# A change to a kernel

A Trainium2 kernel in Tile. Each change is traced through the code before it is run; then its result is given, and at the end why.

## The inputs

The reference program's inputs, by name, type and shape:

~~~text
x: float32 [3125, 256]
src: int32 [50000]
dst: int32 [50000]
edge_attr_2: float32 [50000, 2]
L0_gnn_W_forward: float32 [64, 256]
L0_gnn_W_reverse: float32 [64, 256]
L0_gnn_attn_forward: float32 [1, 4, 64]
L0_mix_Wq: float32 [4, 256, 256]
L0_mix_Wk: float32 [4, 256, 256]
L0_mix_Wv: float32 [4, 256, 256]
L0_mix_Wo: float32 [4, 256, 256]
L0_mix_bo: float32 [4, 256]
L0_mix_ln1_g: float32 [4, 256]
L0_mix_ln1_b: float32 [4, 256]
L0_mix_W1: float32 [4, 256, 1024]
L0_mix_b1: float32 [4, 1024]
L0_mix_W2: float32 [4, 1024, 256]
L0_mix_b2: float32 [4, 256]
L0_mix_ln2_g: float32 [4, 256]
L0_mix_ln2_b: float32 [4, 256]
L0_ffn_gate_w: float32 [256, 8]
L0_ffn_gate_b: float32 [8]
L0_ffn_W1: float32 [8, 256, 512]
L0_ffn_b1: float32 [8, 512]
L0_ffn_W2: float32 [8, 512, 256]
L0_ffn_b2: float32 [8, 256]
L1_gnn_weight: float32 [512, 256]
L1_gnn_bias: float32 [256]
L1_mix_w_qkv: float32 [256, 768]
L1_mix_b_qkv: float32 [768]
L1_mix_kln_g: float32 [32]
L1_mix_kln_b: float32 [32]
L1_mix_vln_g: float32 [32]
L1_mix_vln_b: float32 [32]
L1_mix_w1: float32 [256, 256]
L1_mix_b1: float32 [256]
L1_mix_w2: float32 [256, 256]
L1_mix_b2: float32 [256]
L1_ffn_Wr: float32 [256, 8]
L1_ffn_br: float32 [8]
L1_ffn_W1: float32 [8, 256, 256]
L1_ffn_b1: float32 [8, 256]
L1_ffn_g1: float32 [8, 256]
L1_ffn_be1: float32 [8, 256]
L1_ffn_m1: float32 [8, 256]
L1_ffn_v1: float32 [8, 256]
L1_ffn_W2: float32 [8, 256, 256]
L1_ffn_b2: float32 [8, 256]
L1_ffn_g2: float32 [8, 256]
L1_ffn_be2: float32 [8, 256]
L1_ffn_m2: float32 [8, 256]
L1_ffn_v2: float32 [8, 256]
L1_ffn_Wo: float32 [8, 256, 256]
L1_ffn_bo: float32 [8, 256]
~~~

## The kernel

This version passes the check below. Parts that the changes do not touch are left out, as marked.

~~~python
from contextlib import ExitStack, contextmanager
import concourse.bass as bass
import concourse.tile as tile
from concourse import mybir
from concourse.masks import make_identity
from concourse._compat import with_exitstack
F32 = mybir.dt.float32
I32 = mybir.dt.int32
AF = mybir.ActivationFunctionType
ALU = mybir.AluOpType
AX = mybir.AxisListType
N, E, D = 3125, 50000, 256
P = 125
NT = N // P
# ... lines 15 to 17 left out
FF = 1024
NF = FF // 128
NE = 8
EH = 512
# ... lines 22 to 46 left out
def bc(ap, axis, n):
    a = ap.unsqueeze(axis)
    shape = list(a.shape)
    shape[axis] = n
    return a.to_broadcast(shape)
Q = 128
LAST = N - (NT - 1) * Q
NPAD = NT * Q
QB = 108
# ... lines 56 to 62 left out
ME = 256
HB = EH // 128
MT = (2 * N + NE * (ME - 1)) // ME
ST = -(-N // ME) * ME
# ... lines 67 to 117 left out
    X = pre.tile([Q, NT, D], F32, name="X", tag="X")
    nc.gpsimd.memset(X[:, NT - 1, :], 0.0)
    for t0, n in TG:
# ... lines 121 to 125 left out
def node_dma(eng, sb, dr, t0, n, store=False):
    m = n if t0 + n < NT else n - 1
    parts = []
    if m:
        parts.append((sb[:, 0:m, :], dr[t0 * Q:(t0 + m) * Q, :].rearrange("(t p) c -> p t c", p=Q)))
    if m < n:
        parts.append((sb[0:LAST, m, :], dr[(NT - 1) * Q:N, :]))
    for a, b in parts:
        if store:
            eng.dma_start(b, a)
        else:
            eng.dma_start(a, b)
@with_exitstack
def fast_path(ctx: ExitStack, tc: tile.TileContext, i, out, ident, flag, X):
    nc = tc.nc
    const = ctx.enter_context(tc.tile_pool(name="fconst", bufs=1))
    psum = ctx.enter_context(tc.tile_pool(name="fpsum", bufs=1, space=bass.MemoryType.PSUM))
    dram = ctx.enter_context(tc.tile_pool(name="fdram", bufs=1, space=bass.MemoryType.DRAM))
    stat = ctx.enter_context(tc.tile_pool(name="fstat", bufs=3))
    def ps(kind, shape):
        return psum.tile(shape, F32, name=kind, tag=kind, bufs=2)
    iota = const.tile([Q, Q], F32, name="iota", tag="iota")
    nc.gpsimd.iota(iota, pattern=[[1, Q]], base=0, channel_multiplier=0, allow_small_or_imprecise_dtypes=True)
# ... lines 149 to 151 left out
    earlier = const.tile([Q, Q], F32, name="earlier", tag="earlier")
    nc.gpsimd.memset(earlier, 1.0)
    nc.gpsimd.affine_select(out=earlier, in_=earlier, compare_op=ALU.is_gt, fill=0.0, base=0,
                            pattern=[[1, Q]], channel_multiplier=-1)
    below = const.tile([Q, NE, NE], F32, name="below", tag="below")
    nc.gpsimd.memset(below, 1.0)
    nc.gpsimd.affine_select(out=below, in_=below, compare_op=ALU.is_gt, fill=0.0, base=0,
                            pattern=[[1, NE], [-1, NE]], channel_multiplier=0)
# ... lines 160 to 165 left out
    src1 = const.tile([Q, NS], I32, name="src1", tag="src1")
    tq = const.tile([Q, QB], F32, name="tq", tag="tq")
# ... lines 168 to 174 left out
    def row_load(pool, name, a=0, n=None, **kw):
        lo, hi = _ROWS[name]
        lo += a
        n = hi - lo if n is None else n
        t = pool.tile([Q, n], F32, name=f"r_{name}", tag=f"r_{name}", **kw)
        nc.scalar.dma_start(t, i["rows"][:, lo:lo + n].to_broadcast([Q, n]))
        return t
    def rows(t):
        return LAST if t == NT - 1 else Q
    def width(t0, n):
        return (n - 1) * Q + rows(t0 + n - 1)
    def ln_stats(x, n):
        mv = stat.tile([Q, 5, 2], F32, name="mv", tag="mv")
        for t in range(n):
            st = stat.tile([Q, 6], F32, name="st", tag="st", bufs=4)
            nc.vector.bn_stats(st, x[:, t, :])
            nc.vector.bn_aggr(mv[:, t, :], st)
        rs = stat.tile([Q, 5], F32, name="rs", tag="rs")
        nc.scalar.activation(rs[:, 0:n], mv[:, 0:n, 1], AF.Sqrt, bias=eps5)
        nc.vector.reciprocal(rs[:, 0:n], rs[:, 0:n])
        return mv, rs
    def normed(dst, x, mv, rs, j):
        nc.vector.tensor_scalar(dst, x, mv[:, j, 0:1], rs[:, j:j + 1], op0=ALU.subtract, op1=ALU.mult)
# ... lines 198 to 205 left out
    def gather(dst, tab, idx, b):
        nc.gpsimd.indirect_dma_start(
            out=dst, out_offset=None, in_=tab[:, :],
            in_offset=bass.IndirectOffsetOnAxis(ap=idx[:, b:b + 1], axis=0))
    def one_hot(pool, b, n, tag="oh", bufs=2):
        oh = pool.tile([Q, 4, Q], F32, name="oh", tag=tag, bufs=bufs)
        nc.vector.tensor_tensor(oh[:, 0:n, :], bc(iota, 1, n), bc(tq[:, b:b + n], 2, Q), ALU.is_equal)
# ... lines 213 to 217 left out
    def queued():
        with ExitStack() as s:
            for eng in (nc.vector, nc.scalar, nc.tensor):
                last = next((x for x in reversed(nc.cur_bb.bb.instructions) if x.engine == eng.engine), None)
                if last is not None:
                    s.enter_context(tc.issue_after(last))
            yield
    def softmax_of(pool, lg):
        n = lg.shape[1]
        m = pool.tile([Q, n], F32, name="sm_m", tag="sm_m", bufs=2)
        nc.vector.tensor_reduce(m, lg, AX.X, ALU.max)
        nc.vector.tensor_tensor(lg, lg, bc(m, 2, NE), ALU.subtract)
        nc.scalar.activation(lg, lg, AF.Exp)
        s = pool.tile([Q, n], F32, name="sm_s", tag="sm_s", bufs=2)
        nc.vector.tensor_reduce(s, lg, AX.X, ALU.add)
# ... lines 233 to 235 left out
    def add_biases(pool, t0, n, cw, bt, tag="cwT", bufs=2):
# ... lines 237 to 246 left out
    def add_expert(py, cw, t):
        r = rows(t)
        nc.vector.scalar_tensor_tensor(X[0:r, t, :], py, cw, X[0:r, t, :], op0=ALU.mult, op1=ALU.add)
    slot = const.tile([Q, 2, NT], I32, name="slot", tag="slot")
    gate = const.tile([Q, 2, NT], F32, name="gate", tag="gate")
    used = const.tile([Q, NE], F32, name="used", tag="used")
    nc.gpsimd.iota(used, pattern=[[ST, NE]], base=0, channel_multiplier=0, allow_small_or_imprecise_dtypes=True)
# ... lines 254 to 261 stand in the diff
    g0tab = dram.tile([NPAD, C4], F32, name="g0tab", tag="g0tab")
    with ExitStack() as l0:
        wp = l0.enter_context(tc.tile_pool(name="w0", bufs=1))
        g0 = l0.enter_context(tc.tile_pool(name="g0", bufs=1))
        rowQ = g0.tile([Q, PB], I32, name="rowQ", tag="rowQ")
        cnt = g0.tile([Q, QB], F32, name="cnt", tag="cnt")
        mv1, rs1, mv2, rs2 = (g0.tile([Q, NT] + ([2] if k % 2 == 0 else []), F32, name=f"ln{k}", tag=f"ln{k}")
                              for k in range(4))
        nc.vector.memset(mv1, 0.0)
        table = dram.tile([NPAD, 136], F32, name="table", tag="table")
# ... lines 272 to 278 stand in the diff
        RC = 3
        RQ, RP = RC * CH // 4, RC * CH // 8
        FIRST, DONE = 0.0733, 0.81
        held = {}
        def read_edges(g, part):
            if g * RC >= NCH:
                return
            if part == 0:
                es = g0.tile([Q, RP, 24], F32, name="es", tag="es", bufs=3)
                srcI = g0.tile([Q, 4 * RQ], I32, name="srcI", tag="srcI", bufs=3)
                nil = g0.tile([Q, 4 * RQ], F32, name="nil", tag="nil", bufs=3)
# ... lines 290 to 293 left out
            at = g0.tile([Q, n], I32, name="at", tag="at", bufs=2)
# ... lines 295 to 297 left out
        def sort_edges(g):
            if g * RC >= NCH:
                return
            es, srcI, nil, _ = held[g * RC]
            a = g * RQ
            n = bc(cnt[:, a:a + RQ:2], 2, 12)
            sh = g0.tile([Q, 2, RP, 12], F32, name="sh", tag="vs", bufs=2)
            for k in range(1, 4):
                nc.vector.scalar_tensor_tensor(sh[:, min(k, 2) - 1], n, float(k), es[:, :, 3 * k:3 * k + 12],
                                               op0=ALU.is_equal, op1=ALU.mult)
                if k > 1:
                    nc.vector.tensor_tensor(sh[:, 0], sh[:, 0], sh[:, 1], ALU.add)
            nc.vector.scalar_tensor_tensor(es[:, :, 12:24], n, 4.0, es[:, :, 12:24], op0=ALU.is_ge, op1=ALU.mult)
# ... lines 311 to 313 left out
            own = g0.tile([Q, RQ, 4], F32, name="own", tag="own")
            nc.vector.tensor_tensor(own, bc(cnt[:, a:a + RQ], 2, 4), bc(iota[:, 0:4], 1, RQ), ALU.is_gt)
            own = own.rearrange("p b j -> p (b j)")
            nc.vector.tensor_scalar(nil, own, -1.0, 1e30, op0=ALU.add, op1=ALU.mult)
            nc.vector.scalar_tensor_tensor(own, src, -float(NPAD), own, op0=ALU.add, op1=ALU.mult)
            nc.vector.tensor_scalar(src1[:, 4 * a:4 * (a + RQ)], own, float(NPAD), None, op0=ALU.add)
        def quads_of_edges():
            def tmp(name, shape, dt=F32, tag="", p=Q):
                many = {"gt": 4, "acc0": 4, "oh": 2, "vs": 2}.get(tag, 1)
                return g0.tile([p] + shape, dt, name=name, tag=tag, bufs=many)
            P1 = Q - 3
            W = E // P1
            bI = tmp("bI", [RB], I32, tag="m0", p=1)
            nc.scalar.dma_start(bI, i["dst"].rearrange("(o b j) -> o b j", o=1, j=RE)[:, :, 0])
            dI = tmp("dI", [W + 1], I32, tag="gt", p=P1)
            nc.gpsimd.memset(dI[:, W:W + 1], NPAD)
# ... lines 330 to 332 left out
            sI = tmp("sI", [W], I32, tag="gt", p=P1)
# ... lines 334 to 340 left out
            for k in range(8):
                a = k * SEGM
                if k:
                    nc.gpsimd.dma_start(etab[a:a + 3 * W - 3 * k].rearrange("(p j) -> p j", p=1), ef[0:1, 3 * k:3 * W])
                    a += 3 * W - 3 * k
                q = 1 if k else 0
                nc.gpsimd.dma_start(etab[a:a + 3 * W * (P1 - q)].rearrange("(p j) -> p j", j=3 * W), ef[q:P1, :])
# ... lines 348 to 354 stand in the diff
            pb = ps("seg", [Q, RB])
            nc.tensor.matmul(pb, ones[0:1, :], bF, start=True, stop=True)
            bB = tmp("bB", [RB], tag="m0")
            nc.vector.tensor_copy(bB, pb)
            dF = tmp("dF", [W + 1], tag="gt", p=P1)
            nc.vector.tensor_copy(dF, dI)
            up = tmp("up", [W], tag="gt", p=P1)
            nc.vector.tensor_tensor(up, dF[:, 1:W + 1], dF[:, 0:W], ALU.is_ge)
            nc.vector.tensor_reduce(oks[0:P1, 1:2], up, AX.X, ALU.min)
            nid = tmp("nid", [NT], tag="h1")
            nc.gpsimd.iota(nid, pattern=[[Q, NT]], base=0, channel_multiplier=1, allow_small_or_imprecise_dtypes=True)
            nidI = tmp("nidI", [NT], I32, tag="h11")
            nc.gpsimd.iota(nidI, pattern=[[Q, NT]], base=0, channel_multiplier=1)
            lim = tmp("lim", [2, NT], tag="h2")
            for q, (a, z) in enumerate(SEEK):
                nc.gpsimd.memset(lim[:, 0, q:q + 1], float(a))
                nc.gpsimd.memset(lim[:, 1, q:q + 1], float(z - 1 if z < RB else z))
# ... lines 372 to 378 left out
            nc.vector.tensor_reduce(nb[:, 1:NT], low, AX.X, ALU.add)
            nc.vector.tensor_reduce(nb[:, 0:1], low0, AX.X, ALU.add)
# ... lines 381 to 383 left out
            nc.vector.tensor_tensor(good, nb, lim[:, 0, :], ALU.is_ge)
            nc.vector.tensor_tensor(lim[:, 1, :], nb, lim[:, 1, :], ALU.is_le)
            nc.vector.tensor_tensor(good, good, lim[:, 1, :], ALU.mult)
            nc.vector.tensor_reduce(oks[:, 0:1], good, AX.X, ALU.min)
            nc.vector.tensor_scalar(nb, nb, -1.0, 0.0, op0=ALU.add, op1=ALU.max)
            nbI = tmp("nbI", [NT], I32, tag="h5")
            drow = i["dst"].rearrange("(b j) -> b j", j=RE)
            got = []
            for k, (a, z) in enumerate(((0, 13), (13, 19), (19, NT))):
# ... lines 393 to 395 left out
                g = tmp("got", [z - a, RE], I32, tag="gt" if k else "vals0")
# ... lines 397 to 401 left out
            nc.gpsimd.memset(EC[:, NT:NT + 1], float(E))
            for a, g in got:
                z = a + g.shape[1]
                nc.vector.tensor_tensor(g, g, bc(nidI[:, a:z], 2, RE), ALU.is_lt)
                nc.vector.tensor_reduce(EC[:, a:z], g, AX.X, ALU.add)
            nc.vector.scalar_tensor_tensor(EC[:, 0:NT], nb, float(RE), EC[:, 0:NT], op0=ALU.mult, op1=ALU.add)
# ... lines 408 to 421 left out
            nc.vector.tensor_tensor(deg, mk[:, :, 3], EC[:, 0:NT], ALU.subtract)
# ... lines 423 to 425 left out
            nqI = tmp("nqI", [NT], I32, tag="h5")
# ... lines 427 to 437 left out
            nc.vector.tensor_scalar(oks[:, 2:3], tot[:, NT:NT + 1], float(QB * Q), None, op0=ALU.is_le)
            has = tmp("has", [NT], tag="h10")
            nc.vector.tensor_scalar(nid, nid, float(QB * Q), None, op0=ALU.add)
            nc.vector.tensor_scalar(has, nq, 0.5, None, op0=ALU.is_gt)
            to = tmp("to", [NT], tag="h2")
# ... lines 443 to 446 left out
            toI = tmp("toI", [NT], I32, tag="h5")
            for q in range(NT):
# ... lines 449 to 453 left out
                put = nc.gpsimd.indirect_dma_start(
# ... lines 455 to 489 left out
            eI = tmp("eI", [2, PB], I32, tag="acc0")
# ... lines 491 to 495 left out
            nc.vector.scalar_tensor_tensor(eF[:, 0, :], eF[:, 1, :], float(SEG), eF[:, 0, :], op0=ALU.mult, op1=ALU.add)
            nc.vector.tensor_copy(rowQ, eF[:, 0, :])
            tI = tmp("tI", [2, PB], I32, tag="acc0")
# ... lines 499 to 506 left out
            for w, (a, z, lo, hi) in enumerate(WINS):
                nc.gpsimd.memset(bk[:, 0, a // 2:z // 2 + 1], float(lo * Q))
                nc.gpsimd.memset(bk[:, 1, a // 2:z // 2 + 1], float((hi + 1) * Q))
# ... lines 510 to 512 left out
            nc.vector.tensor_tensor(chk[:, 0, :], ends[:, 0, :], bk[:, 0, :], ALU.is_ge)
            nc.vector.tensor_tensor(chk[:, 1, :], ends[:, 1, :], bk[:, 1, :], ALU.is_lt)
            nc.vector.tensor_reduce(oks[:, 3:4], chk.rearrange("p a b -> p (a b)"), AX.X, ALU.min)
            nc.vector.tensor_tensor(ends, ends, bc(bk[:, 0, :], 1, 2), ALU.subtract)
            le = tmp("le", [len(WINS), 2], tag="gt")
            for w0, w1, n in _runs([(z - a + 1) // 2 for a, z, _, _ in WINS]):
                a, z = WINS[w0][0] // 2, WINS[w1 - 1][1] // 2 + 1
                nc.vector.tensor_copy(le[:, w0:w1, 0], ends[:, 0, a:z:n])
                nc.vector.tensor_copy(le[:, w0:w1, 1], ends[:, 1, a + n - 1:z:n])
            wide = tmp("wide", [len(WINS)], tag="h2")
            nc.vector.tensor_tensor(wide, le[:, :, 1], le[:, :, 0], ALU.subtract)
            nc.vector.tensor_scalar(wide, wide, float(Q - 1), None, op0=ALU.is_le)
            nc.vector.tensor_reduce(oks[:, 4:5], wide, AX.X, ALU.min)
            rc = tmp("rc", [NC], tag="h5")
            nc.gpsimd.iota(rc, pattern=[[Q, NC]], base=0, channel_multiplier=1, allow_small_or_imprecise_dtypes=True)
            for k in range(NC):
                nc.vector.tensor_scalar(wide, le[:, :, 0], rc[:, k:k + 1], None, op0=ALU.is_le)
                nc.vector.scalar_tensor_tensor(mask[:, k, :], le[:, :, 1], rc[:, k:k + 1], wide, op0=ALU.is_ge,
                                               op1=ALU.mult)
            ok = tmp("ok", [1], tag="h6")
            nc.vector.tensor_reduce(ok, oks, AX.X, ALU.min)
# ... lines 534 to 536 left out
            nc.vector.tensor_reduce(ok1, pt, AX.X, ALU.min)
# ... lines 538 to 540 left out
        with ExitStack() as s:
            tmp = s.enter_context(tc.tile_pool(name="t0", bufs=1))
# ... lines 543 to 555 left out
            for t0, n in TG:
                mv, rs = ln_stats(X[:, t0:t0 + n, :], n)
                v = mv1[:, t0:t0 + n, 1]
                nc.vector.tensor_tensor(v, mv[:, 0:n, 1], rs[:, 0:n], ALU.mult)
                nc.vector.tensor_tensor(v, v, rs[:, 0:n], ALU.mult)
                tb = tmp.tile([Q, 5, 136], F32, name="tb", tag="tb", bufs=2)
                for j in range(n):
                    x = X[:, t0 + j, :]
                    normed(x, x, mv, rs, j)
# ... lines 565 to 567 left out
                    pm = ps("mm", [Q, 136])
                    product(pm, [xt[:, k, :] for k in range(KC)],
                            [wcat[:, k].rearrange("p a b -> p (a b)") for k in range(KC)])
                    nc.scalar.copy(tb[:, j, :], pm)
                nc.sync.dma_start(table[t0 * Q:(t0 + n) * Q, :].rearrange("(t p) c -> p t c", p=Q), tb[:, 0:n, :])
# ... lines 573 to 585 stand in the diff
            n, k = CH, 8
            q0, q1 = b0 // 4, b1 // 4
            es, _, nil, first = held[c]
            e3 = es.rearrange("p b (j f) -> p (b j) f", f=3)
            m = m2[c % 2]
            for h0 in range(b0, b1, 8):
                gt = gts.pop(h0)
                nc.vector.tensor_tensor(gt[:, 0:k].rearrange("p j (s c) -> p j s c", s=2),
                                        gt[:, 0:k].rearrange("p j (s c) -> p j s c", s=2),
                                        bc(e3[:, h0 - first:h0 - first + k, 1:3], 3, 68), ALU.mult)
# ... lines 596 to 599 left out
            nc.vector.tensor_tensor(sc, sc, bc(nil[:, b0 - first:b1 - first], 2, 4), ALU.add)
            cm = g0.tile([Q, 4], F32, name="cm", tag="cm", bufs=2)
            nc.vector.tensor_reduce(cm, sc.rearrange("p j h -> p h j"), AX.X, ALU.max)
# ... lines 603 to 605 left out
            m4 = g0.tile([4, 1], F32, name="m4", tag="m4", bufs=2)
            nc.vector.tensor_reduce(m4, pt, AX.X, ALU.max)
            dg = g0.tile([4, 4], F32, name="dg", tag="dg", bufs=2)
# ... lines 609 to 613 left out
            if c:
                nc.vector.tensor_tensor(Mall[:, c, :], pb, Mall[:, c - 1, :], ALU.max)
                R = g0.tile([Q, 4], F32, name="R", tag="R", bufs=2)
                nc.vector.tensor_tensor(R, Mall[:, c - 1, :], Mall[:, c, :], ALU.subtract)
# ... lines 618 to 620 left out
            w = g0.tile([Q, CH, 4], F32, name="w", tag="w", bufs=2)
            nc.vector.tensor_tensor(w[:, 0:n], sc, bc(Mall[:, c, :], 1, n), ALU.subtract)
            nc.scalar.activation(w[:, 0:n], w[:, 0:n], AF.Exp)
            yield
            oh = one_hot(g0, q0, q1 - q0)
            for h0 in range(b0, b1, 8):
                v = g0.tile([Q, 8, C4], F32, name="vals", tag="vals0")
# ... lines 628 to 633 left out
                vs = g0.tile([Q, 2, C4], F32, name="vs", tag="vs", bufs=2)
                nc.vector.tensor_tensor(vs, v4[:, :, 0, :], v4[:, :, 1, :], ALU.add)
                yield
                for b in range(h0 // 4, h0 // 4 + 2):
# ... lines 638 to 643 left out
                    if b == z:
                        to_buckets(w_, open_seg.pop(w_), c, R, z == WINS[w_][1])
                yield
        def to_buckets(w, sg, c, R, ends):
            for q, mask in shares(w):
                if q not in open_acc:
                    open_acc[q] = (g0.tile([Q, C4], F32, name="acc0", tag="acc0", bufs=4), c)
                    ac = open_acc[q][0]
                    if mask is None:
# ... lines 653 to 655 left out
                else:
# ... lines 657 to 661 left out
                    if mask is None:
# ... lines 663 to 665 left out
                if ends and w == OF_BUCKET[q][-1]:
                    nc.sync.dma_start(g0tab[q * Q:(q + 1) * Q, :], open_acc.pop(q)[0])
# ... lines 668 to 670 left out
        def fetch(c, half):
            if c < NCH:
                h0 = c * CH + 8 * half
                gt = g0.tile([Q, 8, 136], F32, name="gt", tag="gt", bufs=4)
                _, srcI, _, first = held[c]
# ... lines 676 to 698 left out
        def mixer():
            deviations(mv1, rs1, 0, NT)
            begun = None
            for l in range(L):
# ... lines 703 to 707 left out
                w1 = wp.tile([Q, KC, FF], F32, name="w1", tag="w1")
                nc.sync.dma_start(w1, i["W1"][l].rearrange("(k p) c -> p k c", p=Q))
                w2 = wp.tile([Q, NF, D], F32, name="w2", tag="w2")
                nc.sync.dma_start(w2, i["W2"][l].rearrange("(k p) c -> p k c", p=Q))
                bo = row_load(wp, "bo", l * D, D)
                b2 = row_load(wp, "b2", l * D, D)
# ... lines 714 to 878 left out
        class Keys:
# ... lines 880 to 884 left out
            def rows(self, z):
                for t in range(self.done, min(z, NT)):
                    while self.normal < min(t + 3, NT):
                        normal(self.hn[:, self.normal, 0:D], self.normal, mv1, rs1)
                        self.normal += 1
                    pt = transposed(self.hn[:, t, 0:D])
                    for k in range(KC):
                        nc.scalar.activation(hT[:, k, t, :], pt[:, k, :], AF.Identity,
                                             bias=col("ln1_b", self.l * KC + k), scale=col("ln1_g", self.l * KC + k))
                    self.done = t + 1
        class Forward:
            def __init__(self, l, chunks, w1, w2, b2):
                self.l, self.chunks, self.b2 = l, chunks, b2
            def rows(self, c, j):
                t, l = self.chunks[c][0] + j, self.l
                h = work.tile([Q, D], F32, name="h2", tag="h", bufs=3)
                normal(h, t, mv2, rs2)
                pt = transposed(h)
                for k in range(KC):
                    nc.scalar.activation(hT[:, k, t, :], pt[:, k, :], AF.Identity,
                                         bias=col("ln2_b", l * KC + k), scale=col("ln2_g", l * KC + k))
                nc.vector.tensor_tensor(X[:, t, :], X[:, t, :], self.b2, ALU.add)
        def edges():
# ... lines 908 to 917 left out
            for k in range(2):
                m2.append(g0.tile([Q, CH, 69], F32, name=f"m{k}", tag=f"m{k}"))
# ... lines 920 to 929 left out
            for c in range(NCH):
                for j, _ in enumerate(chunk(c)):
# ... lines 932 to 940 left out
        wt = g0.tile([Q, KC, NE], F32, name="wt", tag="wt")
        nc.sync.dma_start(wt, i["gate_w"].rearrange("(k p) e -> p k e", p=Q))
        gb = row_load(g0, "gate_b")
        FA = g0.tile([Q, NCH, 4], F32, name="FA", tag="FA")
        def end_of_edges():
            for _ in todo:
                pass
            nc.vector.tensor_tensor(FA, Mall, bc(Mall[:, NCH - 1, :], 1, NCH), ALU.subtract)
            nc.scalar.activation(FA, FA, AF.Exp)
        def fold(t0, n):
            xs = X[:, t0:t0 + n, :]
            x0 = g0.tile([Q, 4, D], F32, name="x0", tag="gt", bufs=4)
            if t0 + n == NT:
                nc.vector.memset(x0[:, n - 1, :], 0.0)
            node_dma(nc.sync, x0[:, 0:n, :], i["x"], t0, n)
            ac = g0.tile([Q, 4, C4], F32, name="ac", tag="gt", bufs=4)
# ... lines 957 to 959 left out
            nc.vector.tensor_tensor(xs, xs, x0[:, 0:n, :], ALU.add)
            a4 = ac[:, 0:n, :].rearrange("p j (h f) -> p j h f", f=65)
            F = g0.tile([Q, 4, 4], F32, name="F", tag="F", bufs=2)
            for j in range(n):
                nc.vector.tensor_copy(F[:, j, :], FA[:, closed[t0 + j], :])
            den = g0.tile([Q, 4, 4], F32, name="den", tag="den", bufs=2)[:, 0:n]
# ... lines 966 to 970 left out
            x4 = xs.rearrange("p j (h f) -> p j h f", f=64)
            nc.vector.tensor_tensor(x4, x4, a4[:, :, :, 0:64], ALU.add)
            yield
        def dispatch(t0, n):
# ... lines 975 to 984 stand in the diff
                hx = work.tile([Q, KC, Q], F32, name="hx", tag="qT")
                nc.scalar.copy(hx, pt)
                yield
                product(pg[:, j, :], [hx[:, k, :] for k in range(KC)], [wt[:, k, :] for k in range(KC)])
            def small(name):
                return g0.tile([Q, 4, NE], F32, name=name, tag=name, bufs=2)[:, 0:n, :]
            lg = small("lg")
            nc.vector.tensor_tensor(lg, pg, bc(gb, 1, n), ALU.add)
            ov = g0.tile([Q, 2, 4, NE, NE], F32, name="over", tag="gt", bufs=4)
            over, more = ov[:, 0, 0:n], ov[:, 1, 0:n]
            nc.vector.tensor_tensor(over, bc(lg, 2, NE), bc(lg, 3, NE), ALU.is_equal)
# ... lines 996 to 1000 left out
            nc.vector.tensor_reduce(took, over, AX.X, ALU.add)
            nc.vector.tensor_scalar(took, took, 1.5, None, op0=ALU.is_lt)
            yield
            if t0 + n == NT:
                nc.gpsimd.affine_select(out=took[:, n - 1, :], in_=took[:, n - 1, :], compare_op=ALU.is_gt, fill=0.0,
                                        base=LAST, pattern=[[0, NE]], channel_multiplier=-1)
# ... lines 1007 to 1015 left out
            sf = slotF[:, :, t0:t0 + n]
            sel = small("sel")
            nc.vector.scalar_tensor_tensor(sel, took, -BIG, at, op0=ALU.mult, op1=ALU.add)
            nc.vector.tensor_reduce(sf[:, 0, :], sel, AX.X, ALU.min)
            nc.vector.tensor_scalar(sf[:, 0, :], sf[:, 0, :], BIG, None, op0=ALU.add)
# ... lines 1021 to 1026 stand in the diff
                    put = nc.gpsimd.indirect_dma_start(
                        out=tok[:, :], out_offset=bass.IndirectOffsetOnAxis(ap=slot[0:r, k, t0 + j:t0 + j + 1], axis=0),
                        in_=hd[0:r, j, :], in_offset=None)
                    tc.add_to_no_dep_group("tok", put.ins)
                    tc.declare_no_dep(put.ins, group="tok", reason="no two tokens have the same row of an expert")
            yield
            softmax_of(g0, lg)
            cw = small("cw")
            nc.vector.tensor_tensor(cw, took, lg, ALU.mult)
            for k in range(2):
                nc.vector.tensor_tensor(sel, at, bc(sf[:, k, :], 2, NE), ALU.is_equal)
                nc.vector.tensor_tensor(sel, sel, cw, ALU.mult)
                nc.vector.tensor_reduce(gate[:, k, t0:t0 + n], sel, AX.X, ALU.add)
            yield
        done, due, todo, late, cleared = 0.0, 0.0, edges(), [], 0
        for step in mixer():
# ... lines 1043 to 1046 left out
            if late:
                for _ in range(2 if len(late) > 1 else 1):
                    with queued():
                        if late and next(late[0], 0) == 0:
                            late.pop(0)
            while due is not None and done >= due:
                with queued():
                    due = next(todo, (0, None))[1]
        for rest in late:
            for _ in rest:
# ... lines 1057 to 1065 left out
    def layer1_weights():
# ... lines 1067 to 1083 left out
        for k in range(KC + 1):
            v = (w["qkv"][:, k, D:3 * D] if k < KC else w["kvb"]).rearrange("p (h d) -> p h d", d=DH)
            nc.vector.tensor_reduce(hm[:, k, :], v, AX.X, ALU.add)
            nc.vector.tensor_scalar(hm[:, k, :], hm[:, k, :], 1.0 / DH, None, op0=ALU.mult)
            nc.vector.tensor_tensor(v, v, bc(hm[:, k, :], 2, DH), ALU.subtract)
# ... lines 1089 to 1097 left out
        for s, row in enumerate((lng, lnb)):
            nc.vector.tensor_copy(four[:, s, :].rearrange("p (h d) -> p h d", d=DH), bc(row[:, 1, :], 1, Q // DH))
# ... lines 1100 to 1104 left out
        for s in range(2):
# ... lines 1106 to 1108 left out
            nc.vector.tensor_scalar(w["cf"][:, 2 * s + 1, :], w["cf"][:, 2 * s, :], vc[:, 1:2], float((1, N)[s]),
# ... lines 1110 to 1113 left out
    with ExitStack() as l0e:
        ew = l0e.enter_context(tc.tile_pool(name="ew", bufs=2))
        SPE = mybir.EngineType.SP
        MR = MT - NE
        exI = ew.tile([Q, MR], I32, name="exI", tag="exI", bufs=1)
# ... lines 1119 to 1124 stand in the diff
                return ew.tile([Q] + shape, dt, name=name, tag=name, bufs=1)
            tiles, ti = tmp("tiles", [NE]), tmp("ti", [NE], I32)
            nc.vector.tensor_tensor(tiles, used, first, ALU.subtract)
            nc.vector.tensor_scalar(tiles, tiles, float(ME - 1), None, op0=ALU.add)
            nc.vector.tensor_copy(ti, tiles)
# ... lines 1130 to 1137 left out
            nth, eidx = iota[:, 0:MR], iota[:, 0:NE]
            eoh = tmp("eoh", [MR, NE])
            nc.vector.tensor_tensor(eoh, bc(upto, 1, MR), bc(nth, 2, NE), ALU.is_le)
            ex = tmp("ex", [MR])
            nc.vector.tensor_reduce(ex, eoh, AX.X, ALU.add)
            nc.vector.tensor_scalar(ex, ex, float(NE - 1), None, op0=ALU.min)
            nc.vector.tensor_copy(exI, ex)
            nc.vector.tensor_tensor(eoh, bc(eidx, 1, MR), bc(ex, 2, NE), ALU.is_equal)
            nc.vector.tensor_tensor(tiles, upto, tiles, ALU.subtract)
            start = tmp("start", [NE])
# ... lines 1148 to 1154 stand in the diff
            nc.vector.tensor_copy(rowI, row)
# ... lines 1156 to 1179 stand in the diff
                v1, v2, v3, rr = i["e_W1"][k:k + 1, :, :], i["e_W2"][k:k + 1, :, :], i["e_b2"][k:k + 1, :], k * ST
                src = tok[rr:rr + ME, :]
            else:
                re = nc.values_load(exI[0:1, k - NE:k - NE + 1], engines=(SPE,), min_val=0, max_val=NE - 1)
# ... lines 1184 to 1190 stand in the diff
            w2 = ew.tile([Q, HB, D], F32, name="ew2", tag="ew2", bufs=3)
            nc.sync.dma_start(w2, v2.rearrange("o (k p) c -> p (o k) c", p=Q))
            b2 = ew.tile([Q, D], F32, name="eb2", tag="eb2", bufs=3)
            nc.sync.dma_start(b2, v3.to_broadcast([Q, D]))
            return w1, w2, hr, b2
        def turned(hr):
            pt = ps("tr", [Q, KC, 2, Q])
            for j in range(2):
                for c in range(KC):
                    nc.tensor.transpose(pt[:, c, j, :], hr[:, j, c * Q:(c + 1) * Q], ident)
            hT = ew.tile([Q, KC, ME], F32, name="hTe", tag="hTe")
            nc.vector.tensor_copy(hT, pt.rearrange("p c j q -> p c (j q)"))
            return hT
        table = table_of_tiles()
        def tiles_of_experts(k0, k1):
            nonlocal l1w
# ... lines 1207 to 1213 stand in the diff
                    product(pm, [w1[:, c, f * 128:(f + 1) * 128] for c in range(KC)], [hT[:, c, :] for c in range(KC)])
                    nc.scalar.activation(gT[:, f, :], pm, AF.Gelu,
                                         bias=be[:, f, k:k + 1] if k < NE else b1[:, k - NE, f:f + 1])
                if k + 1 < k1:
                    hT = turned(loaded[k + 1][2])
                py = ps("acc", [Q, 2, D])
                for j in range(2):
                    product(py[:, j, :], [gT[:, f, j * Q:(j + 1) * Q] for f in range(HB)],
# ... lines 1222 to 1228 stand in the diff
                    continue
                next(table, None)
                if k >= 9 and k % 3 == 0:
                    l1w = next(ready, l1w)
# ... lines 1233 to 1236 left out
        OFTEN = MT - 4
        tiles_of_experts(0, OFTEN)
        rest = nc.values_load(restI[0:1, 0:1], min_val=0, max_val=MR)
        with tc.If(rest > OFTEN - NE):
            tiles_of_experts(OFTEN, MT)
# ... lines 1242 to 1247 left out
    def norms_of_experts():
        for s in ("1", "2"):
# ... lines 1250 to 1254 left out
            nc.vector.tensor_tensor(b, cols_of("f_b" + s), cols_of("f_m" + s), ALU.subtract)
# ... lines 1256 to 1263 left out
    for k in range(4):
        nc.vector.memset(kvs[k][:, :, Q:Q + 1], 1.0)
    yes, yts = {}, {}
    def fetch_y(g):
# ... lines 1268 to 1279 stand in the diff
        r = rows(t)
        for k in range(2):
            nc.vector.scalar_tensor_tensor(X[0:r, t, :], yes[g][0:r, 2 * (t - t0) + k, :], gate[0:r, k, t:t + 1],
                                           X[0:r, t, :], op0=ALU.mult, op1=ALU.add)
        st = stat.tile([Q, 6], F32, name="st", tag="st", bufs=4)
# ... lines 1285 to 1299 left out
    def product_y(t):
        t0, n = ENT[ENT_OF[t]]
        if t == t0:
            yts[t0] = c4("yt").rearrange("p a (b c) -> p (a b) c", c=D)
        py = ps("seg", [Q, D])
        product(py, [xT[:, k, t, :] for k in range(KC)], [l1w["g"][:, KC + k, :] for k in range(KC)])
        nc.scalar.copy(yts[t0][:, t - t0, :], py)
        if t == t0 + n - 1:
            nc.sync.dma_start(xtab[t0 * Q:(t0 + n) * Q, :].rearrange("(t p) c -> p t c", p=Q), yts.pop(t0)[:, 0:n, :])
    def keys_values():
        cx = [ps("acc", [Q, Q + 1]) for _ in range(2)]
        ks = ps("seg", [Q, 2, Q + 1])
        def sums(t):
            kv, r = kvs[t % 4], rows(t)
# ... lines 1314 to 1318 left out
        for t in range(NT + 3):
            if t < NT:
# ... lines 1321 to 1327 left out
                nc.vector.tensor_reduce(va, sq, AX.X, ALU.add)
# ... lines 1329 to 1369 left out
        for _ in kvsteps:
# ... lines 1371 to 1406 left out
    def route(ts):
        t0, n = ts[-1], len(ts)
        xs = X[:, t0:t0 + n, :]
        mv, rs = ln_stats(xs, n)
# ... lines 1411 to 1426 left out
        for _ in add_biases(wk, t0, n, rw, l1w["fbo"], tag="c4", bufs=7):
# ... lines 1428 to 1472 left out
        py = ps("acc", [Q, D])
        product(py, [xT[:, k, q, :] for k in range(KC)], [l1w["g"][:, k, :] for k in range(KC)])
        o = wk.tile([Q, D], F32, name="o", tag="h", bufs=2)
        nc.scalar.activation(o, ac, AF.Copy, scale=rdeg[:, q:q + 1])
# ... lines 1477 to 1548 left out
def general_path(ctx: ExitStack, tc: tile.TileContext, i, out, x0):
    nc = tc.nc
    const = ctx.enter_context(tc.tile_pool(name="const", bufs=1))
    psum = ctx.enter_context(tc.tile_pool(name="psum", bufs=1, space=bass.MemoryType.PSUM))
    dram = ctx.enter_context(tc.tile_pool(name="dram", bufs=1, space=bass.MemoryType.DRAM))
    def ps(kind, shape):
        bufs = {"tr": 2, "mm": 2, "acc": 2, "eq": 1, "seg": 1}[kind]
# ... lines 1556 to 1559 left out
    before = const.tile([P, P], F32, name="before", tag="before")
    nc.gpsimd.memset(before, 1.0)
    nc.gpsimd.affine_select(out=before, in_=before, compare_op=ALU.is_gt, fill=0.0, base=0,
                            pattern=[[-1, P]], channel_multiplier=1)
    below = const.tile([P, NE, NE], F32, name="below", tag="below")
    nc.gpsimd.memset(below, 1.0)
    nc.gpsimd.affine_select(out=below, in_=below, compare_op=ALU.is_gt, fill=0.0, base=0,
                            pattern=[[1, NE], [-1, NE]], channel_multiplier=0)
    spare = const.tile([P, 1], F32, name="spare", tag="spare")
    nc.gpsimd.iota(spare, pattern=[[0, 1]], base=N, channel_multiplier=1,
                   allow_small_or_imprecise_dtypes=True)
# ... lines 1571 to 1576 left out
    zero = const.tile([P, C0], F32, name="zero", tag="zero")
# ... lines 1578 to 1602 left out
    stat = ctx.enter_context(tc.tile_pool(name="stat", bufs=2))
    def ln_stats(x):
        mv = stat.tile([P, NT, 2], F32, name="mv", tag="mv")
# ... lines 1606 to 1611 left out
        rs = stat.tile([P, NT], F32, name="rs", tag="rs")
        nc.vector.reciprocal(rs, sd)
        return mv, rs
    def normed(dst, x, t, mv, rs):
        nc.vector.tensor_scalar(dst, x[:, t, :], mv[:, t, 0:1], rs[:, t:t + 1],
                                op0=ALU.subtract, op1=ALU.mult)
# ... lines 1618 to 1650 left out
    def gather(dst, tab, tile_no):
        nc.gpsimd.indirect_dma_start(
            out=dst, out_offset=None, in_=tab[:, :],
            in_offset=bass.IndirectOffsetOnAxis(ap=src[:, tile_no:tile_no + 1], axis=0))
    def nodes(ap):
        return ap.rearrange("(p t) c -> p t c", t=NT)
    with ExitStack() as l0:
        X = x0[0:P]
        nc.sync.dma_start(X, nodes(i["x"]))
        edge = l0.enter_context(tc.tile_pool(name="edge", bufs=1))
# ... lines 1661 to 1666 left out
        mv, rs = ln_stats(X)
# ... lines 1668 to 1671 left out
        wp = l0.enter_context(tc.tile_pool(name="w0", bufs=1))
# ... lines 1673 to 1683 left out
        for t0 in range(0, NT, 5):
# ... lines 1685 to 1721 left out
        H = 4
        for i0 in range(0, ET, H):
# ... lines 1724 to 1736 left out
            off = edge.tile([P, H], F32, name="off", tag="off", bufs=2)
# ... lines 1738 to 1746 left out
        for l in range(L):
# ... lines 1748 to 1752 left out
            w1 = wp.tile([128, KC, FF], F32, name="w1", tag="w1")
            nc.sync.dma_start(w1, i["W1"][l].rearrange("(k p) c -> p k c", p=128))
            w2 = wp.tile([128, NF, D], F32, name="w2", tag="w2")
            nc.sync.dma_start(w2, i["W2"][l].rearrange("(k p) c -> p k c", p=128))
            bo = row_load(wp, "bo", l * D, D)
            b2 = row_load(wp, "b2", l * D, D)
            mv, rs = ln_stats(X)
# ... lines 1760 to 1836 left out
            mv, rs = ln_stats(X)
# ... lines 1838 to 1860 left out
    X = x0[0:P]
    nc.sync.dma_start(X, nodes(i["x"]))
    with ExitStack() as l0f:
        fold = l0f.enter_context(tc.tile_pool(name="fold", bufs=2))
        for t0 in range(0, NT, 5):
            xs = X[:, t0:t0 + 5, :]
# ... lines 1867 to 1886 left out
    def normed_T(pool, x):
        xT = pool.tile([128, KC, NT, P], F32, name="xT", tag="xT")
        mv, rs = ln_stats(x)
# ... lines 1890 to 1908 left out
        for t0, n in CHUNKS:
# ... lines 1910 to 1921 left out
    with ExitStack() as l0e:
        ep = l0e.enter_context(tc.tile_pool(name="ep", bufs=1))
        ew = l0e.enter_context(tc.tile_pool(name="ew", bufs=2))
        xT = normed_T(ep, X)
        pr = router(ep, xT, "gate_w", "gate_b")
        over = ep.tile([P, NT, NE, NE], F32, name="over", tag="over")
# ... lines 1928 to 1937 left out
        NB = EH // 128
        for e in range(NE):
            w1 = ew.tile([128, KC, EH], F32, name="ew1", tag="ew1")
            nc.sync.dma_start(w1, i["e_W1"][e].rearrange("(k p) c -> p k c", p=128))
            w2 = ew.tile([128, NB, D], F32, name="ew2", tag="ew2")
# ... lines 1943 to 1954 left out
    with ExitStack() as l1:
        lp = l1.enter_context(tc.tile_pool(name="lp", bufs=1))
        work = l1.enter_context(tc.tile_pool(name="work1", bufs=2))
        edge = l1.enter_context(tc.tile_pool(name="edge1", bufs=1))
        xn = lp.tile([P, NT, D], F32, name="xn", tag="xn")
        xT = lp.tile([128, KC, NT, P], F32, name="xnT", tag="xnT")
        xtab = dram.tile([N, D], F32, name="xtab", tag="xtab")
        mv, rs = ln_stats(X)
        for t0 in range(0, NT, 5):
# ... lines 1964 to 1969 left out
        H = 4
# ... lines 1971 to 1982 left out
        w1 = weights("m_w1", D)
        w2 = weights("m_w2", D)
# ... lines 1985 to 2020 left out
        for t0, n in CHUNKS:
# ... lines 2022 to 2044 left out
        for t0 in range(0, NT, 5):
# ... lines 2046 to 2073 left out
    with ExitStack() as l1e:
        ep = l1e.enter_context(tc.tile_pool(name="ep1", bufs=1))
        ew = l1e.enter_context(tc.tile_pool(name="ew1", bufs=2))
# ... lines 2077 to 2115 left out
def kernel(**inputs):
# ... lines 2117 to 2134 left out
    rows = {
# ... lines 2136 to 2166 left out
~~~

## The check

Each version is built for the chip and then run in the instruction-level simulator with its race detector on. The run must end, and the outputs must be finite and agree with the reference within bounds. A version can fail by a data race, a semaphore race, a deadlock, NaN or inf, wrong values, a read of memory that it has not written, or a refusal by the build. The simulator fills memory that was never written with NaN and refuses most reads of bytes that still belong to an earlier tile. Tile gives a tile its slot at its first write; tiles of one tag take their slots in the order in which the code first writes them, while other ready work may be reordered; a deadlock over slots is found when the kernel is built.

## Change 1, to the kernel above

~~~diff
--- before.py
+++ after.py
@@ -254,8 +254,9 @@
     first = const.tile([Q, NE], F32, name="first", tag="first")
     nc.gpsimd.iota(first, pattern=[[ST, NE]], base=0, channel_multiplier=0, allow_small_or_imprecise_dtypes=True)
     slotF = const.tile([Q, 2, NT], F32, name="slotF", tag="slotF")
-    tok = dram.tile([NE * ST, D], F32, name="tok", tag="tok")
-    yex = dram.tile([MT * ME, D], F32, name="yex", tag="yex")
+    tok = dram.tile([NE * ST, D + 2], F32, name="tok", tag="tok")
+    NONE = 2 * NPAD + 1
+    y2 = dram.tile([3 * NPAD + NE * ST, D], F32, name="y2", tag="y2")
     Mall = const.tile([Q, NCH, 4], F32, name="Mall", tag="Mall")
     closed = {}
     xtab = dram.tile([NPAD + 1, D], F32, name="xtab", tag="xtab")
@@ -272,7 +273,7 @@
         SEGM = 24 * SEG
         etab = dram.tile([8 * SEGM], F32, name="etab", tag="etab")
         marks = dram.tile([QB * Q + NPAD, 4], F32, name="marks", tag="marks")
-        zero = g0.tile([Q, Q], F32, name="zero", tag="zero")
+        zero = g0.tile([Q, Q + 1], F32, name="zero", tag="zero")
         nc.vector.memset(zero, 0.0)
         oks = const.tile([Q, 8], F32, name="oks", tag="oks")
         nc.vector.memset(oks, 1.0)
@@ -348,7 +349,7 @@
                 a += 3 * W * (P1 - q)
                 nc.gpsimd.dma_start(etab[a:(k + 1) * SEGM].rearrange("(p j) -> p j", p=1), zero[0:1, 0:(k + 1) * SEGM - a])
             nc.gpsimd.dma_start(marks[0:QB * Q, :].rearrange("(p a r) c -> p a (r c)", p=QB, a=4),
-                                bc(zero[0:QB, :], 1, 4))
+                                bc(zero[0:QB, 0:Q], 1, 4))
             yield
             bF = tmp("bF", [RB], tag="vs", p=1)
             nc.vector.tensor_copy(bF, bI)
@@ -573,13 +574,11 @@
         def clear(e):
             with queued():
                 nc.vector.memset(zero, 0.0)
-            nc.sync.dma_start(tok[e * ST:(e + 1) * ST, :].rearrange("(p r) (h c) -> p (r h) c", p=Q, h=2),
-                              bc(zero, 1, 2 * ST // Q))
+            n = ST // Q * (D + 2) // (Q + 1)
+            nc.sync.dma_start(tok[e * ST:(e + 1) * ST, :].rearrange("(p r) c -> p (r c)", p=Q)
+                              .rearrange("p (n c) -> p n c", n=n), bc(zero, 1, n))
             if e == NE - 1:
-                nc.sync.dma_start(xtab[NPAD:NPAD + 1, :].rearrange("o (h c) -> o h c", h=2), bc(zero[0:1, :], 1, 2))
-                a = (MT - 4) * ME
-                nc.sync.dma_start(yex[a:MT * ME, :].rearrange("(p r) (h c) -> p (r h) c", p=Q, h=2),
-                                  bc(zero, 1, 8 * ME // Q))
+                nc.sync.dma_start(xtab[NPAD:NPAD + 1, :].rearrange("o (h c) -> o h c", h=2), bc(zero[0:1, 0:Q], 1, 2))
         m2 = []
         def chunk(c):
             b0, b1 = c * CH, (c + 1) * CH
@@ -975,10 +974,12 @@
             xs = X[:, t0:t0 + n, :]
             mv, rs = ln_stats(xs, n)
             yield
-            hd = g0.tile([Q, 4, D], F32, name="hd", tag=f"m{t0 // 4 % 2}")
+            hd = g0.tile([Q, 4, D + 2], F32, name="hd", tag=f"m{t0 // 4 % 2}")
+            nc.gpsimd.iota(hd[:, 0:n, D], pattern=[[Q, n]], base=t0 * Q + 1, channel_multiplier=1,
+                           allow_small_or_imprecise_dtypes=True)
             pg = ps("seg", [Q, n, NE])
             for j in range(n):
-                normed(hd[:, j, :], xs[:, j, :], mv, rs, j)
+                normed(hd[:, j, 0:D], xs[:, j, :], mv, rs, j)
             yield
             for j in range(n):
                 pt = transposed(hd[:, j, :])
@@ -1021,6 +1022,7 @@
             nc.vector.tensor_tensor(sel, took, at, ALU.mult)
             nc.vector.tensor_reduce(sf[:, 1, :], sel, AX.X, ALU.max)
             nc.vector.tensor_copy(slot[:, :, t0:t0 + n], sf)
+            nc.vector.tensor_scalar(hd[:, 0:n, D + 1], sf[:, 0, :], float(NONE), None, op0=ALU.add)
             for j in range(n):
                 r = rows(t0 + j)
                 for k in range(2):
@@ -1119,6 +1121,9 @@
         rowI = ew.tile([Q, MR], I32, name="rowI", tag="rowI", bufs=1)
         restI = ew.tile([Q, 1], I32, name="restI", tag="restI", bufs=1)
         b1 = ew.tile([Q, MR, HB], F32, name="b1", tag="b1", bufs=1)
+        rowF = ew.tile([Q, MR], F32, name="rowF", tag="rowF", bufs=1)
+        nth2 = ew.tile([Q, 2], F32, name="nth2", tag="nth2", bufs=1)
+        nc.gpsimd.iota(nth2, pattern=[[Q, 2]], base=0, channel_multiplier=1, allow_small_or_imprecise_dtypes=True)
         be = cols_of("e_b1").rearrange("p (e f) -> p f e", f=HB)
         def table_of_tiles():
             def tmp(name, shape, dt=F32):
@@ -1148,7 +1153,7 @@
             nc.vector.scalar_tensor_tensor(start, tiles, -float(ME), first, op0=ALU.mult, op1=ALU.add)
             pick = tmp("pick", [MR, NE])
             nc.vector.tensor_tensor(pick, eoh, bc(start, 1, MR), ALU.mult)
-            row = tmp("row", [MR])
+            row = rowF
             nc.vector.tensor_reduce(row, pick, AX.X, ALU.add)
             nc.vector.scalar_tensor_tensor(row, nth, float(ME), row, op0=ALU.mult, op1=ALU.add)
             nc.vector.tensor_scalar(row, row, float(ME), float(NE * ST - ME), op0=ALU.add, op1=ALU.min)
@@ -1156,24 +1161,6 @@
             for f in range(HB):
                 nc.vector.tensor_tensor(pick, eoh, bc(be[:, f, :], 1, MR), ALU.mult)
                 nc.vector.tensor_reduce(b1[:, :, f], pick, AX.X, ALU.add)
-            yield
-            thr, off = tmp("thr", [NE, 2]), tmp("off", [NE, 2])
-            nc.vector.tensor_copy(thr[:, :, 0], first)
-            nc.vector.tensor_scalar(thr[:, :, 1], first, float(ME), None, op0=ALU.add)
-            nc.vector.scalar_tensor_tensor(off[:, :, 0], eidx, -float(ME), first, op0=ALU.mult, op1=ALU.add)
-            nc.vector.tensor_scalar(off[:, :, 1], start, float(ME - NE * ME), None, op0=ALU.add)
-            inc = tmp("inc", [2 * NE])
-            off = off.rearrange("p e s -> p (e s)")
-            nc.vector.tensor_copy(inc, off)
-            nc.vector.tensor_tensor(inc[:, 1:2 * NE], off[:, 1:2 * NE], off[:, 0:2 * NE - 1], ALU.subtract)
-            sp = tmp("sp", [2 * NT, 2 * NE])
-            sl = slotF.rearrange("p k t -> p (k t)")
-            nc.vector.tensor_tensor(sp, bc(sl, 2, 2 * NE), bc(thr.rearrange("p e s -> p (e s)"), 1, 2 * NT), ALU.is_ge)
-            nc.vector.tensor_tensor(sp, sp, bc(inc, 1, 2 * NT), ALU.mult)
-            back = tmp("back", [2 * NT])
-            nc.vector.tensor_reduce(back, sp, AX.X, ALU.add)
-            nc.vector.tensor_tensor(back, sl, back, ALU.subtract)
-            nc.vector.tensor_copy(slot.rearrange("p k t -> p (k t)"), back)
             yield
         def load(k):
             if k < NE:
@@ -1184,7 +1171,7 @@
                 rr = nc.values_load(rowI[0:1, k - NE:k - NE + 1], engines=(SPE,), min_val=0, max_val=NE * ST - ME)
                 v1, v2, v3 = (i[n][bass.ds(re, 1)] for n in ("e_W1", "e_W2", "e_b2"))
                 src = tok[bass.ds(rr, ME), :]
-            hr = ew.tile([Q, 2, D], F32, name="hr", tag="hr", bufs=3)
+            hr = ew.tile([Q, 2, D + 2], F32, name="hr", tag="hr", bufs=3)
             nc.sync.dma_start(hr, src.rearrange("(j p) c -> p j c", p=Q))
             w1 = ew.tile([Q, KC, EH], F32, name="ew1", tag="ew1", bufs=3)
             nc.sync.dma_start(w1, v1.rearrange("o (k p) c -> p (o k) c", p=Q))
@@ -1207,7 +1194,18 @@
             loaded = {k: load(k) for k in range(k0, min(k0 + 3, k1))}
             hT = turned(loaded[k0][2])
             for k in range(k0, k1):
-                w1, w2, _, b2 = loaded.pop(k)
+                w1, w2, hr, b2 = loaded.pop(k)
+                to, toI = (ew.tile([Q, 2, 2] if dt is F32 else [Q, 2], dt, name=f"to{dt is I32}", tag=f"to{dt is I32}",
+                                   bufs=3) for dt in (F32, I32))
+                own = ew.tile([Q, 2], F32, name="own", tag="own", bufs=3)
+                if k < NE:
+                    nc.vector.tensor_scalar(own, nth2, float(k * ST + NONE), None, op0=ALU.add)
+                else:
+                    nc.vector.tensor_scalar(own, nth2, rowF[:, k - NE:k - NE + 1], float(NONE), op0=ALU.add, op1=ALU.add)
+                nc.vector.tensor_tensor(to[:, 0], hr[:, :, D + 1], own, ALU.is_equal)
+                nc.vector.scalar_tensor_tensor(to[:, 0], to[:, 0], -float(NPAD), hr[:, :, D], op0=ALU.mult, op1=ALU.add)
+                nc.vector.scalar_tensor_tensor(to[:, 1], hr[:, :, D], 0.0, own, op0=ALU.is_equal, op1=ALU.mult)
+                nc.vector.scalar_tensor_tensor(toI, to[:, 0], float(NPAD - 1), to[:, 1], op0=ALU.add, op1=ALU.add)
                 gT = ew.tile([Q, HB, ME], F32, name="egT", tag="egT")
                 for f in range(HB):
                     pm = ps("mm", [Q, ME])
@@ -1222,7 +1220,12 @@
                             [w2[:, f, :] for f in range(HB)])
                 yo = ew.tile([Q, 2, D], F32, name="yo", tag="yo", bufs=3)
                 nc.vector.tensor_tensor(yo, py, bc(b2, 1, 2), ALU.add)
-                nc.scalar.dma_start(yex[k * ME:(k + 1) * ME, :].rearrange("(j p) c -> p j c", p=Q), yo)
+                for j in range(2):
+                    put = nc.gpsimd.indirect_dma_start(
+                        out=y2[:, :], out_offset=bass.IndirectOffsetOnAxis(ap=toI[:, j:j + 1], axis=0),
+                        in_=yo[:, j, :], in_offset=None)
+                    tc.add_to_no_dep_group("y2", put.ins)
+                    tc.declare_no_dep(put.ins, group="y2", reason="no two rows go to the same row")
                 if k + 3 < k1:
                     loaded[k + 3] = load(k + 3)
                 if k0:
@@ -1268,12 +1271,8 @@
         if g < len(ENT):
             t0, n = ENT[g]
             yes[g] = wk.tile([Q, 8, D], F32, name="ye", tag="gt1", bufs=3)
-            for j in range(n):
-                r = rows(t0 + j)
-                for k in range(2):
-                    nc.gpsimd.indirect_dma_start(
-                        out=yes[g][0:r, 2 * j + k, :], out_offset=None, in_=yex[:, :],
-                        in_offset=bass.IndirectOffsetOnAxis(ap=slot[0:r, k, t0 + j:t0 + j + 1], axis=0))
+            for k in range(2):
+                node_dma(nc.sync, yes[g][:, k:2 * n:2, :], y2[k * NPAD:(k + 1) * NPAD, :], t0, n)
     def add_y(t):
         g = ENT_OF[t]
         t0, n = ENT[g]
~~~

### Trace

1. Hunks in order.
- `tok` widens to `[NE*ST, D+2]`; `NONE`; `yex` gives way to DRAM `y2` of `3*NPAD + NE*ST` rows.
- `zero` becomes `[Q, Q+1]`; the `marks` clear slices it to `0:Q`.
- `clear`: new reshape for 258-wide rows; the `xtab` row uses `0:Q`; the `yex` tail clear goes.
- `dispatch`: `hd` (tags `m0`/`m1`) is `[Q,4,258]`; a GpSimd iota fills column D, VectorE fills column D+1; `normed` writes `0:D`; `transposed(hd[:, j, :])` stays.
- `rowF`, `nth2` added in pool `ew`; `row = rowF`; the remap of `slot` is removed.
- `hr` widens; `to`, `toI`, `own` added; `yo` is scattered into `y2` by GpSimd indirect DMA, group "y2".
- `fetch_y` reads `y2` by `node_dma`.

2. Constants. NT = 25, NPAD = 3200, LAST = 3125 − 3072 = 53. ST = 13·256 = 3328. MT = (6250 + 2040)//256 = 32, MR = 24, OFTEN = 28. NONE = 6401. `y2` has 9600 + 26624 = 36224 rows.

3. Does the `tok` clear divide? ST//Q = 26 rows per partition, 26·258 = 6708, n = 6708//129 = 52, and 52·129 = 6708 exactly. `bc(zero, 1, 52)` is `[128,52,129]` and matches. Columns D and D+1 of unfilled rows are therefore 0. The `etab` tail slices `zero[0:1, ...]` with a length that fitted 128 columns, so it fits 129. The `marks` shape is `[108,4,128]` on both sides.

4. Is `hd` whole before the scatter into `tok`? `hd[:, 0:n, D]` gets t0·128 + 1 + p + 128·j, the node id plus one, on SBUF, where GpSimd may write. Columns `0:D` come from `normed`. Column D+1 gets `sf[:, 0, :] + NONE`, written before the `put` loop. All 258 columns of `hd[0:r, j, :]` are written, and Tile orders the DMA after the three writers.

5. Slot size of tag `m0`/`m1`. `hd` grows from 4096 to 4128 bytes per partition. Another tile of the tag is `[Q, CH, 69]`. `fetch` uses `c * CH + 8 * half` and `one_hot` takes at most 4 quads, which suggests CH = 16, 4416 bytes. The slot then does not grow; otherwise it grows by at most 32 bytes per tag.

6. Does `transposed(hd[:, j, :])` now read column 257 before it is written, or pass 258 columns to a transpose? The body of `transposed` is left out. Its printed sibling `turned` slices `c * Q:(c + 1) * Q` for c in `range(KC)`, columns 0 to 255. The callers read the result as `pt[:, k, :]` for k < KC, and `hx` is `[Q, KC, Q]`. A loop of that form touches neither new column. The printed lines show no fault at this call, though they do not prove its absence.

7. The index arithmetic in `tiles_of_experts`. `hr[p, j]` is `tok` row rr + 128·j + p. `nth2` = p + 128·j, so `own` = row + 6401. For k < NE, rr = k·ST; otherwise `rowF`, the float from which `rowI` is copied.
- Filled row, first choice: `hr[:, :, D + 1]` = slot0 + 6401 equals `own`. `to[:,0]` = −3200 + id + 1, `to[:,1]` = 0, `toI` = id. Node 0 goes to row 0, node 3124 to row 3124.
- Second choice: no match, `toI` = id + 1 + 3199 = 3200 + id, rows 3200 to 6324.
- Empty row: both columns are 0, `own` ≥ 6401, so no match. `to[:,1]` = `own`, `toI` = 3199 + 6401 + row = 9600 + row. Row 0 gives 9600; row 26623 gives 36223, the last row of `y2`.
All values are integers below 2^24, exact in fp32. `sf[:,0]` passes through −BIG and +BIG; BIG is left out, but the same value is copied to `slot` and so names the row that was written. Indices within one DMA are unique, since a token sits once per expert.

8. Does `gate` agree? `gate[:, k]` selects by `sf[:, k, :]`; k = 0 is the minimum slot, which lands in `y2[0:NPAD]`, and `add_y` reads `2*(t-t0)+k`. `fetch_y` passes `yes[g][:, k:2*n:2, :]`, n entries, so entry m is index 2m + k. For the last group `node_dma` reads `dr[3072:3125]` into `[0:53]`, and `add_y` reads `0:r`. Pad rows 3125 to 3199 are never read.

9. Is every read row of `y2` written, now that the `yex` tail clear is gone? That clear covered tiles 28 to 31, skipped when `rest > OFTEN - NE` is false. In `y2` only token rows are read. Each token with two distinct experts has two `tok` rows, each in a tile that runs: the first 256 rows per expert for k < 8, the others through `row`. Skipped tiles hold no used rows. A token with one slot only would leave its second row unwritten, but `took` is rank < 1.5 with ties broken, which gives two.

10. Surplus tiles. For m at or beyond the count of extra tiles, `ex` clamps to 7 and `row` runs past expert 7's last tile, clamped at 26368. That tile is expert 7's rows 3072 to 3327, filled only above 3072 tokens. Typical loads near 780 give about 3 to 4 tiles per expert. Surplus tiles see empty rows, and write 9600 + row. Two surplus tiles that both clamp to 26368 would write the same scrap rows with no dependency between them, against the stated reason. Clamping needs about nine surplus tiles past expert 7's last: extra tiles total at least 25 − 8 = 17, so m < 20 leaves at most 3 surplus, and m < 24 at most 7. From tile index 3 or 4, seven more reach 11 at most, below the clamp index 12. No repeat arises under a roughly even routing.

11. Is `rowF` written before tile 8 reads it? `next(table, None)` runs at the end of each trip from k = 0. `load(8)` is issued in trip 5 and reads `rowI`, copied from `row` in the same segment, so the segment is traced by then. The new read in trip 8 comes later on VectorE, with Tile's dependency. Removing one `yield` leaves `next` with its default.

12. Slots and ordering. `hr` (bufs 3) is now read in trip k by four VectorE ops, before `load(k + 3)` is traced at the end of trip k, so the slot frees without a cycle. `toI` and `yo` (bufs 3) are released by the GpSimd scatters, which depend only on trip k. The removed remap took the write to `slot` with it, and `fetch_y` no longer reads `slot`. The no-dep group removes edges among the puts only; the `node_dma` reads of `y2` are outside the group and follow the `If` block. The removed `sp` (3200 bytes) outweighs the small new tiles.

13. Weighing. No printed line yields a certain fault. The open points are the hidden `transposed` on a 258-wide operand, and repeated scrap rows under skewed routing. The riskiest new access is the scatter into `y2`, closed by `toI` = id, 3200 + id or 9600 + row within 36224 rows. The forecast is a pass.

Verdict before the run: it passes the check (chance of passing: 70 in 100).

### Result

The version passed the check. It also gave the right result on a Trainium2 chip.

## Why change 1 passed

A near version failed with a data race:

~~~text
RaceCondition: Single-core race (core 0)
WRITE(y2_111) without proper synchronization with prior op WRITE(y2_111) that updates DMASW7_49 to 1328, but this WRITE only waited on DMASW7_49 >= 1312. Both are SDMA packets (numbered per (queue, engine) ring, over the whole run, in the order their producers registered them): prior is packet #663 on SWDGE queue 0 (qPoolDynamic) engine 0; current is packet #665 on SWDGE queue 0 (qPoolDynamic) engine 0: same ring (engine 0), but no packet from #663 up to (not including) #665 carries DMB or WB, and a bit on the later packet itself orders nothing before it. Remedy: DMB or WB on the earlier packe [cut]
[cut]
~~~

From that version to this one (the hunks that bear on the fault; one other is left out):

~~~diff
--- before.py
+++ after.py
@@ -256,5 +256,6 @@
     slotF = const.tile([Q, 2, NT], F32, name="slotF", tag="slotF")
     tok = dram.tile([NE * ST, D + 2], F32, name="tok", tag="tok")
-    y2 = dram.tile([3 * NPAD + ME, D], F32, name="y2", tag="y2")
+    NONE = 2 * NPAD + 1
+    y2 = dram.tile([3 * NPAD + NE * ST, D], F32, name="y2", tag="y2")
     Mall = const.tile([Q, NCH, 4], F32, name="Mall", tag="Mall")
     closed = {}
@@ -1124,7 +1125,4 @@
         nth2 = ew.tile([Q, 2], F32, name="nth2", tag="nth2", bufs=1)
         nc.gpsimd.iota(nth2, pattern=[[Q, 2]], base=0, channel_multiplier=1, allow_small_or_imprecise_dtypes=True)
-        none2 = ew.tile([Q, 2], F32, name="none2", tag="none2", bufs=1)
-        nc.gpsimd.iota(none2, pattern=[[Q, 2]], base=2 * NPAD + 1, channel_multiplier=1,
-                       allow_small_or_imprecise_dtypes=True)
         be = cols_of("e_b1").rearrange("p (e f) -> p f e", f=HB)
         def table_of_tiles():
@@ -1200,8 +1198,12 @@
                 to, toI = (ew.tile([Q, 2, 2] if dt is F32 else [Q, 2], dt, name=f"to{dt is I32}", tag=f"to{dt is I32}",
                                    bufs=3) for dt in (F32, I32))
-                base = float(k * ST) if k < NE else rowF[:, k - NE:k - NE + 1]
-                nc.vector.scalar_tensor_tensor(to[:, 0], hr[:, :, D + 1], base, nth2, op0=ALU.subtract, op1=ALU.is_equal)
+                own = ew.tile([Q, 2], F32, name="own", tag="own", bufs=3)
+                if k < NE:
+                    nc.vector.tensor_scalar(own, nth2, float(k * ST + NONE), None, op0=ALU.add)
+                else:
+                    nc.vector.tensor_scalar(own, nth2, rowF[:, k - NE:k - NE + 1], float(NONE), op0=ALU.add, op1=ALU.add)
+                nc.vector.tensor_tensor(to[:, 0], hr[:, :, D + 1], own, ALU.is_equal)
                 nc.vector.scalar_tensor_tensor(to[:, 0], to[:, 0], -float(NPAD), hr[:, :, D], op0=ALU.mult, op1=ALU.add)
-                nc.vector.scalar_tensor_tensor(to[:, 1], hr[:, :, D], 0.0, none2, op0=ALU.is_equal, op1=ALU.mult)
+                nc.vector.scalar_tensor_tensor(to[:, 1], hr[:, :, D], 0.0, own, op0=ALU.is_equal, op1=ALU.mult)
                 nc.vector.scalar_tensor_tensor(toI, to[:, 0], float(NPAD - 1), to[:, 1], op0=ALU.add, op1=ALU.add)
                 gT = ew.tile([Q, HB, ME], F32, name="egT", tag="egT")
~~~

The weak place is the scatter into `y2`. `tc.declare_no_dep(put.ins, group="y2", ...)` removes the ordering among the puts, so the code must give each put its own rows. Token rows go to id or 3200 + id. An empty `tok` row goes to 3199 + `own` = 9600 + its `tok` row, through `scalar_tensor_tensor(to[:, 1], hr[:, :, D], 0.0, own, ...)`, and `y2` has `NE * ST` scrap rows for this.

The near version multiplied by `none2`, 6401 + p + 128·j in every tile, so all tiles sent their empty rows to 9600 to 9855, the `ME` rows after `3 * NPAD`. The message names two SWDGE writes of `y2_111`, packets #663 and #665 on one ring, the wait one DMA's 16 short (1312 against 1328). They are likely two tiles' scatters on a shared scrap row. The rule comes from the Trainium skill, "DMA: Bandwidth & Descriptors": a later descriptor on the same queue may finish writing before an earlier one. The message agrees. `fetch_y` reads no scrap row, so that race likely left the values intact on a chip (not run).

One case remains in the passing version: two tiles clamped to row `NE * ST - ME` under routing skewed to expert 7 would repeat rows (not run).

The trace in hindsight. The forecast was right. Step 7 decided it with `toI` = 9600 + row for empty rows, and step 10 tested repeats across tiles. Step 12 is false in "read in trip k by four VectorE ops": three read `hr`, and the `toI` instruction reads only `to`. The slot argument stands. Step 5 guessed CH = 16, step 6 rested on the left-out `transposed`, step 9 on the left-out tie-breaking, and step 10 on left-out tile counts and assumed even routing. The pass settles the space, `transposed` and unwritten-row doubts for these inputs. The clamped repeat of step 10 stays open.

To carry over. When indirect scatters are put in a no-dependency group, compute the destination index for every kind of row, padding and empty rows included, and check that it differs across all DMAs of the group, not only within one.
